# The last two output pieces of the W3 phase: read-back, vector add and plain store on the SP queue in place of the accumulating DMA

A Trainium2 kernel in raw Bass for eight cores, reviewed for correctness before it was run.

## The reference

~~~python
import numpy as np
import jax
import jax.numpy as jnp
def _softmax(x, axis=-1):
    return jax.nn.softmax(x, axis=axis)
def _gelu(x):
    return jax.nn.gelu(x, approximate=True)
def _silu(x):
    return jax.nn.silu(x)
def _sigmoid(x):
    return jax.nn.sigmoid(x)
def _layernorm(x, axis=-1, eps=1e-5):
    m = jnp.mean(x, axis=axis, keepdims=True)
    v = jnp.var(x, axis=axis, keepdims=True)
    return (x - m) / jnp.sqrt(v + eps)
def _scatter_add(tgt, idx, src, axis=0):
    return tgt.at[idx].add(src)
def _segment_sum(src, seg, n):
    return jax.ops.segment_sum(src, seg, n)
kernel_name = 'mk_prb_d1_jaxref_2048_968005'
def setup_inputs(seed: int = 0):
    np.random.seed(seed)
    _w = jnp.asarray
    def _L0_attn_setup():
        import jax, jax.numpy as jnp
        import numpy as np
        HIDDEN = 2048
        INTER = 4096
        KCONV = 4096
        DT_RANK = 128
        SSM_N = 16
        B_SZ, SEQ = (2, 4096)
        key = jax.random.key(seed)
        ks = jax.random.split(key, 8)
        s = 0.02
        return {'hidden_states': jax.random.normal(ks[0], (B_SZ, SEQ, HIDDEN), jnp.float32), 'W_in': jax.random.normal(ks[1], (2 * INTER, HIDDEN), jnp.float32) * s, 'conv_w': jax.random.normal(ks[2], (INTER, KCONV), jnp.float32) * s, 'W_x': jax.random.normal(ks[3], (DT_RANK + 2 * SSM_N, INTER), jnp.float32) * s, 'W_dt': jax.random.normal(ks[4], (INTER, DT_RANK), jnp.float32) * s, 'b_dt': jax.random.normal(ks[5], (INTER,), jnp.float32) * s, 'D': jnp.ones((INTER,), jnp.float32), 'W_out': jax.random.normal(ks[6], (HIDDEN, INTER), jnp.float32) * s}
    _L0_attn_in = _L0_attn_setup()
    def _L0_ffn_setup():
        import jax, jax.numpy as jnp
        import numpy as np
        B, P = (32, 256)
        DIMS = [2048, 4096, 4096, 2048]
        key = jax.random.key(seed)
        ks = jax.random.split(key, 7)
        def lin(k, fan_out, fan_in):
            s = 1.0 / np.sqrt(fan_in)
            return jax.random.uniform(k, (fan_out, fan_in), jnp.float32, -s, s)
        return {'classifier_input': jax.random.normal(ks[0], (B, P, DIMS[0]), jnp.float32), 'W1': lin(ks[1], DIMS[1], DIMS[0]), 'b1': jax.random.uniform(ks[2], (DIMS[1],), jnp.float32, -0.02, 0.02), 'W2': lin(ks[3], DIMS[2], DIMS[1]), 'b2': jax.random.uniform(ks[4], (DIMS[2],), jnp.float32, -0.02, 0.02), 'W3': lin(ks[5], DIMS[3], DIMS[2]), 'b3': jax.random.uniform(ks[6], (DIMS[3],), jnp.float32, -0.02, 0.02)}
    _L0_ffn_in = _L0_ffn_setup()
    _d = {
        "L0_attn_hidden_states": _L0_attn_in["hidden_states"],
        "L0_attn_W_in": _L0_attn_in["W_in"],
        "L0_attn_conv_w": _L0_attn_in["conv_w"],
        "L0_attn_W_x": _L0_attn_in["W_x"],
        "L0_attn_W_dt": _L0_attn_in["W_dt"],
        "L0_attn_b_dt": _L0_attn_in["b_dt"],
        "L0_attn_D": _L0_attn_in["D"],
        "L0_attn_W_out": _L0_attn_in["W_out"],
        "L0_ffn_W1": _L0_ffn_in["W1"],
        "L0_ffn_b1": _L0_ffn_in["b1"],
        "L0_ffn_W2": _L0_ffn_in["W2"],
        "L0_ffn_b2": _L0_ffn_in["b2"],
        "L0_ffn_W3": _L0_ffn_in["W3"],
        "L0_ffn_b3": _L0_ffn_in["b3"],
    }
    _x0 = _d["L0_attn_hidden_states"]
    _d["L0_attn_hidden_states"] = jax.random.normal(jax.random.fold_in(jax.random.key(seed), 1), (1, 8192, 2048), dtype=_x0.dtype)
    del _x0
    return _d
def reference(L0_attn_hidden_states, L0_attn_W_in, L0_attn_conv_w, L0_attn_W_x, L0_attn_W_dt, L0_attn_b_dt, L0_attn_D, L0_attn_W_out, L0_ffn_W1, L0_ffn_b1, L0_ffn_W2, L0_ffn_b2, L0_ffn_W3, L0_ffn_b3):
    def _L0_attn_ref(hidden_states, W_in, conv_w, W_x, W_dt, b_dt, D, W_out):
        import jax, jax.numpy as jnp
        import numpy as np
        HIDDEN = 2048
        INTER = 4096
        KCONV = 4096
        DT_RANK = 128
        SSM_N = 16
        B_SZ, SEQ = (2, 4096)
        xz = jnp.einsum('bsh,ih->bsi', hidden_states, W_in)
        x, z = jnp.split(xz, 2, axis=-1)
        x = jnp.einsum('bsk,ik->bsi', x, conv_w)
        x_proj = jnp.einsum('bsi,pi->bsp', x, W_x)
        delta_raw = x_proj[..., :DT_RANK]
        B = x_proj[..., DT_RANK:DT_RANK + SSM_N]
        C = x_proj[..., DT_RANK + SSM_N:]
        delta = jax.nn.softplus(jnp.einsum('bsr,ir->bsi', delta_raw, W_dt))
        y = x * D
        z = jax.nn.silu(z)
        return jnp.einsum('bsi,hi->bsh', y * z, W_out)
    def _L0_ffn_ref(classifier_input, W1, b1, W2, b2, W3, b3):
        import jax, jax.numpy as jnp
        import numpy as np
        B, P = (32, 256)
        DIMS = [2048, 4096, 4096, 2048]
        x = classifier_input
        x = jax.nn.relu(jnp.einsum('bpd,hd->bph', x, W1) + b1)
        x = jax.nn.relu(jnp.einsum('bpd,hd->bph', x, W2) + b2)
        out = jnp.einsum('bpd,od->bpo', x, W3) + b3
        return out
    x = L0_attn_hidden_states
    xn = _layernorm(x, axis=-1)
    x = x + _L0_attn_ref(xn, L0_attn_W_in, L0_attn_conv_w, L0_attn_W_x, L0_attn_W_dt, L0_attn_b_dt, L0_attn_D, L0_attn_W_out) + _L0_ffn_ref(xn, L0_ffn_W1, L0_ffn_b1, L0_ffn_W2, L0_ffn_b2, L0_ffn_W3, L0_ffn_b3)
    return x
~~~

## The kernel before

This version passed the check below.

Parts that the change does not touch are left out, as marked.

~~~python
import numpy as np
import ml_dtypes
from contextlib import ExitStack
import concourse.bass as bass
import concourse.mybir as mybir
from concourse.bass_utils import run_bass_kernel_spmd
F32 = mybir.dt.float32
F16 = mybir.dt.float16
BF16 = mybir.dt.bfloat16
AF = mybir.ActivationFunctionType
ALU = mybir.AluOpType
HID = 2048
INTER = 4096
SEQ = 8192
N_CORES = 8
TC = SEQ // N_CORES
NT = TC // 128
TH = 512
NPAIR = 16
NCH = 4
CW = 256
NRING = 7
BLK = {"11": 0, "22": 1, "12": 2, "21": 3}
FM = [
    dict(w="WX", nk=8, kind="copy", dst="X1S", src=None),
    dict(w="WZ", nk=8, kind="silu", dst="ZS", src=None),
    dict(w="W1", nk=8, kind="relu", bcol=0, dst="H1S", src=None),
    dict(w="WC", nk=16, kind="gate", dst="GS", src="X1S"),
    dict(w="W2", nk=16, kind="relu", bcol=32, dst="H2S", src="H1S"),
]
TM = [
    dict(w="WO", src="GS"),
    dict(w="W3", src="H2S"),
]
class Ctr:
    def __init__(self, name):
        self.name = name
        self.v = 0
        self.h = None
class Line:
    def __init__(self):
        self.ops = []
        self.met = {}
    def need(self, *toks):
        for t in toks:
            if t is None:
                continue
            c, v = t
            if self.met.get(c, 0) < v:
                self.met[c] = v
                self.ops.append(lambda e, c=c, v=v: e.wait_ge(c.h, v))
    def do(self, fn, c=None, n=1):
        if c is None:
            self.ops.append(fn)
            return None
        c.v += n
        self.ops.append(lambda e: fn(e).then_inc(c.h, n))
        return (c, c.v)
def build_program():
    nc = bass.Bass("TRN2", target_bir_lowering=False)
    dram = {}
    def din(name, shape, dt):
        dram[name] = nc.dram_tensor(name, shape, dt, kind="ExternalInput")
    din("X", [TC, HID], F32)
    for st in FM:
        din(st["w"], [128, NPAIR * 4 * st["nk"] * 128], F16)
    for st in TM:
        din(st["w"], [128, NCH * 4 * 16 * CW], F16)
    din("CONST", [128, 97], F32)
    din("IDH", [128, 128], BF16)
    din("BB3", [128, HID], F32)
    dram["OUT"] = nc.dram_tensor("OUT", [TC, HID], F32, kind="ExternalOutput")
    for name in ("X1S", "ZS", "H1S", "GS", "H2S"):
        dram[name] = nc.dram_tensor(name, [128, 4 * 16 * TH], BF16, kind="Internal")
    sp, pool, pe, dve, act = Line(), Line(), Line(), Line(), Line()
    ctrs = []
    def ctr(name):
        c = Ctr(name)
        ctrs.append(c)
        return c
    c_pe, c_act, c_dve, c_pool = ctr("pe"), ctr("act"), ctr("dve"), ctr("pool")
    c_wr = [ctr(f"wr{i}") for i in range(12)]
    c_wo = [ctr(f"wo{i}") for i in range(9)]
    c_xl = [ctr(f"xl{i}") for i in range(NT)]
    c_k = [ctr(f"k{i}") for i in range(2)]
    c_st = [ctr(f"st{i}") for i in range(3)]
    c_zl = [ctr(f"zl{i}") for i in range(3)]
    c_fl = [ctr(f"fl{i}") for i in range(7)]
    c_hl = [ctr(f"hl{i}") for i in range(4)]
    c_bx = [ctr(f"bx{i}") for i in range(2)]
    c_b3 = ctr("b3")
    c_rs = [ctr(f"rs{i}") for i in range(NRING)]
    with ExitStack() as ctx:
        def sb(name, cols, dt):
            return ctx.enter_context(nc.sbuf_tensor(name, [128, cols], dt))
        sF = sb("sF", 7 * 8192, BF16)
        sW = sb("sW", 9 * 4096, F16)
        sM = sb("sM", 5120, F32)
        sST = sb("sST", NT * 32, F32)
        sCN = sb("sCN", 97, F32)
        sID = sb("sID", 128, BF16)
        ps = [ctx.enter_context(nc.psum_tensor(f"ps{b}", [128, 512], F32)) for b in range(8)]
        for c in ctrs:
            c.h = ctx.enter_context(nc.semaphore(c.name))
        def f_at(slot, dt=BF16, lo=0, n=8192):
            ap = sF[:, slot * 8192 + lo:slot * 8192 + lo + n]
            return ap if dt == BF16 else ap.bitcast(dt)
        def f_f32(slot, half):
            return sF[:, slot * 8192 + half * 4096:slot * 8192 + (half + 1) * 4096].bitcast(F32)
        def e_buf(i):
            return sM[:, i * 512:(i + 1) * 512]
        def fbuf(i):
            return sM[:, 1024 + i * 512:1024 + (i + 1) * 512]
        def stg(i, q=None):
            ap = sM[:, 2048 + i * 1024:2048 + (i + 1) * 1024].bitcast(BF16)
            return ap if q is None else ap[:, q * 512:(q + 1) * 512]
        def ring(i):
            return sM[:, 1024 + i * 512:1024 + (i + 1) * 512]
        def b3_at(half):
            c0 = 1024 + NRING * 512 + half * CW
            return sM[:, c0:c0 + CW].unsqueeze(1).broadcast_to([128, 2, CW])
        def by_tiles(ap):
            return ap.rearrange("p (b i) -> p b i", b=2)
        tk_cn = act.do(lambda e: e.dma_start(sCN[:], dram["CONST"][:]), c_k[0], 16)
        tk_id = act.do(lambda e: e.dma_start(sID[:], dram["IDH"][:]), c_k[1], 16)
        def xt(j):
            if j < 6:
                return f_f32(4 + j // 2, j % 2)
            return sW[:, (j - 2) * 4096:(j - 1) * 4096].bitcast(F32)
        def xtm(j):
            return sM[:, (j % 4) * 1024:(j % 4 + 1) * 1024].bitcast(BF16)
        tk_x = {}
        tk_norm = {}
        def load_x(j):
            tk_x[j] = sp.do(lambda e: e.dma_start(xt(j), dram["X"][j * 128:(j + 1) * 128, :]),
                            c_xl[j], 16)
        pairs = [(si, p) for si in range(len(FM)) for p in range(NPAIR)]
        NG = len(pairs)
        gran = [None] * 18
        tk_wr = {}
        raw_at = {}
        def raw_base(g):
            nk = FM[pairs[g][0]]["nk"]
            return (g % 6) * 4096 if nk == 8 else ((g - 48) % 3) * 8192
        holder = [None] * 12
        next_w = [0]
        def load_ready(upto, ahead):
            while next_w[0] < min(NG, upto + 1 + ahead):
                g = next_w[0]
                n4 = 4 * FM[pairs[g][0]]["nk"] * 128
                places = range(raw_base(g) // 2048, (raw_base(g) + n4) // 2048)
                if any(holder[x] is not None and holder[x] > upto for x in places):
                    return
                load_w(g)
                for x in places:
                    holder[x] = g
                next_w[0] += 1
        def load_w(g):
            si, p = pairs[g]
            st = FM[si]
            nk = st["nk"]
            n = nk * 128
            base = raw_base(g)
            raw_at[g] = base
            g0, gn = base // 2048, 4 * n // 2048
            ci = 2 * (base // 4096)
            toks = [None, None]
            for a in ((1, 0) if g == 0 else (0, 1)):
                sp.need(*[gran[x] for x in range(g0 + a * gn // 2, g0 + (a + 1) * gn // 2)])
                c0 = (p * 4 + 2 * a) * n
                toks[a] = sp.do(
                    lambda e, a=a, c0=c0, base=base, n=n, w=st["w"]:
                    e.dma_start(sW[:, base + 2 * a * n:base + (2 * a + 2) * n],
                                dram[w][:, c0:c0 + 2 * n]),
                    c_wr[ci + a], 16)
            tk_wr[g] = toks
        def w_at(g, m):
            n = FM[pairs[g][0]]["nk"] * 128
            if m in (3, 7, 6, 4):
                c0 = raw_at[g] + {3: 0, 7: 1, 6: 2, 4: 3}[m] * n
            else:
                c0 = 24576 + (g % 2) * 6144 + {5: 0, 2: 1, 1: 2}[m] * 2048
            return c0, n
        tk_w = {}
        def w_op(line, c, out, a, b, sub):
            return line.do(lambda e: e.tensor_tensor(out, a, b, ALU.subtract if sub else ALU.add), c)
        def w_sum(g, m):
            c0, n = w_at(g, m)
            raw = [sW[:, raw_at[g] + i * n:raw_at[g] + (i + 1) * n] for i in range(4)]
            out = sW[:, c0:c0 + n]
            a, b, sub = {5: (0, 1, False), 2: (2, 3, False), 1: (0, 3, False),
                         6: (2, 0, True), 7: (1, 3, True)}[m]
            dve.need(tk_wr[g][0] if m == 5 else None, tk_wr[g][1] if m != 5 else None)
            if m in (5, 2, 1):
                dve.need(gran[c0 // 2048])
            else:
                dve.need(tk_w[(g, {6: 2, 7: 5}[m])], tk_w[(g, 1)])
            tk_w[(g, m)] = w_op(dve, c_dve, out, raw[a], raw[b], sub)
        form = {}
        form_tok = {}
        rawblk = {}
        def f_sum(si, m, out, a, b, sub, dt, nchunk, n, toks):
            got = []
            w = n // nchunk
            for i in range(nchunk):
                dve.need(*toks)
                o, x, y = (v[:, i * w:(i + 1) * w] for v in (out, a, b))
                got.append(w_op(dve, c_dve, o, x, y, sub))
            form[(si, m)] = out
            form_tok[(si, m)] = got
        tk_pe = {}
        def product(key, si, m, bank, g, extra):
# ... lines 213 to 216 left out
            ftok = form_tok[(si, m)]
            per = nk // len(ftok)
            if m in (3, 4):
                pe.need(tk_wr[g][0 if m == 3 else 1])
# ... lines 221 to 238 left out
        EVB = [4, 5, 6, 7]
        evac_of = {}
        ev_n = [0]
        def stats_dve(j):
            sbase = j * 32
            dve.need(tk_x[j])
            for q in range(4):
                t = dve.do(lambda e, q=q: e.bn_stats(sST[:, sbase + q * 6:sbase + q * 6 + 6],
                                                     xt(j)[:, q * 512:(q + 1) * 512]), c_dve)
            dve.need(t)
            return dve.do(lambda e: e.bn_aggr(sST[:, sbase + 24:sbase + 26],
                                              sST[:, sbase:sbase + 24]), c_dve)
        def rstd_act(j, tok):
            sbase = j * 32
# ... lines 253 to 267 left out
        def norm_halves(j):
            sbase = j * 32
            for q in (1, 0):
                dve.need(tk_rstd[j], tk_x[j], tk_tr[j - 4])
                tk_norm[j] = dve.do(lambda e, q=q: e.tensor_scalar(
                    xtm(j)[:, q * 1024:(q + 1) * 1024], xt(j)[:, q * 1024:(q + 1) * 1024],
                    sST[:, sbase + 24:sbase + 25], sST[:, sbase + 27:sbase + 28],
                    ALU.subtract, ALU.mult), c_dve)
                tk_half[(j, q)] = tk_norm[j]
        def negmean_dve(j):
            sbase = j * 32
            dve.need(tok_a[j])
            tk_neg[j] = dve.do(lambda e: e.tensor_scalar(
                sST[:, sbase + 29:sbase + 30], sST[:, sbase + 24:sbase + 25], -1.0, None, ALU.mult), c_dve)
        def nmr_act(j):
            sbase = j * 32
# ... lines 284 to 316 left out
        XN = {"22": (0, 0), "11": (0, 4096), "12": (2, 0), "21": (2, 4096)}
        def evac_tr(j, q, line):
            b, tok = tr_tok[(j, q)]
            blk = f"{q + 1}{j // 4 + 1}"
            s, lo = XN[blk]
            dst = f_at(s, F16, lo, 4096).rearrange("p (k t) -> p k t", k=8)[:, :, (j % 4) * 128:(j % 4 + 1) * 128]
            src = ps[b][:].bitcast(BF16).rearrange("p (k t) -> p k t", k=8)
            if line is dve:
                dve.need(tok)
                t = dve.do(lambda e: e.tensor_copy(dst, src), c_dve)
            else:
                act.need(tok)
                t = act.do(lambda e: e.activation(dst, src, AF.Copy, bias=0.0, scale=1.0), c_act)
            bank_tok[b] = evac_of[(j, q)] = t
            tk_evac.setdefault(blk, []).append(t)
        xn = {b: f_at(s, F16, lo, 4096) for b, (s, lo) in XN.items()}
        OUT1, OUT3, OUT4 = f_at(3, F16, 0, 4096), f_at(1, F16, 0, 4096), f_at(1, F16, 4096, 4096)
        def by_tile(ap, t):
            return ap.rearrange("p (k t) -> p k t", k=8)[:, :, t * 128:(t + 1) * 128]
        def tile_form(m, t):
            out, a, b, sub = {1: (OUT1, "11", "22", False), 3: (OUT3, "12", "22", True)}[m]
            dve.need(evac_of[(t, 0)] if m == 1 else evac_of[(t + 4, 0)], evac_of[(t + 4, 1)])
            tok = w_op(dve, c_dve, by_tile(out, t), by_tile(xn[a], t), by_tile(xn[b], t), sub)
            form[(0, m)], form_tok[(0, m)] = out, [tok]
        def S(j):
            tok_a[j] = stats_dve(j)
        def N(j):
            norm(j, dve, c_dve)
        def N_act(j):
            nmr_act(j)
# ... lines 347 to 431 left out
        def x_copy(j):
            rows = slice(j * 128, (j + 1) * 128)
            tk_xc[j] = act.do(lambda e: e.dma_start(dram["OUT"][rows, :], dram["X"][rows, :]), c_bx[j % 2], 16)
        tk_s2, tk_d, tk_e, tk_c22, tk_c11 = {}, {}, {}, {}, {}
        tk_o = {}
# ... lines 437 to 443 left out
        def snap_b(g):
            _, b, _ = banks(g)
            act.need(tk_pe[(g, 2)], tk_c11.get(g - 2), tk_o.get((g - 2, "11")), tk_c22.get(g - 2))
            tk_s2[g] = act.do(lambda e: e.activation(e_buf(g % 2), ps[b][:], AF.Copy, bias=0.0, scale=1.0), c_act)
        def make_d(g):
            a, _, _ = banks(g)
            dve.need(tk_s2[g], tk_pe[(g, 5)])
            tk_d[g] = dve.do(lambda e: e.tensor_tensor(e_buf(g % 2), ps[a][:], e_buf(g % 2), ALU.add), c_dve)
        def make_e(g):
            _, _, c = banks(g)
            dve.need(tk_d[g], tk_pe[(g, 1)])
            tk_e[g] = dve.do(lambda e: e.tensor_tensor(e_buf(g % 2), ps[c][:], e_buf(g % 2), ALU.subtract), c_dve)
        def bias_of(st, p, half):
            col = st["bcol"] + half * 16 + p
# ... lines 458 to 460 left out
        def free_stage(line, g):
            line.need(tk_store.get(g - 3))
        def emit_final(g, blk, src, tok):
            si, p = pairs[g]
            st = FM[si]
            half = int(blk[0]) - 1
            dst = stg(g % 3, BLK[blk])
            kind = st["kind"]
            if kind == "gate":
                dve.need(tok, tk_z[g])
                tk_o[(g, blk)] = dve.do(lambda e: e.scalar_tensor_tensor(
                    dst, src, d_of(p, half), dst, ALU.mult, ALU.mult), c_dve)
                return
            act.need(tok)
            free_stage(act, g)
            if kind == "copy":
                fn = lambda e: e.activation(dst, src, AF.Copy, bias=0.0, scale=1.0)
            elif kind == "silu":
                fn = lambda e: e.activation(dst, src, AF.Silu, bias=0.0, scale=1.0)
            else:
                fn = lambda e: e.activation(dst, src, AF.Relu, bias=bias_of(st, p, half), scale=1.0)
            tk_o[(g, blk)] = act.do(fn, c_act)
        def close(g, m):
# ... lines 484 to 495 left out
            else:
                out = e_buf(g % 2)
            t = dve.do(lambda e: e.tensor_tensor(out, ps[bank][:], e_buf(g % 2), ALU.add), c_dve)
            (tk_c22 if m == 6 else tk_c11)[g] = t
            if direct:
# ... lines 501 to 503 left out
        def store_pair(g):
            si, p = pairs[g]
            d = dram[FM[si]["dst"]][:, :].rearrange("p (b k t) -> p b k t", b=4, k=16)[:, :, p, :]
            pool.need(*[tk_o[(g, b)] for b in BLK])
            tk_store[g] = pool.do(
                lambda e: e.dma_start(d, stg(g % 3).rearrange("p (b t) -> p b t", b=4)), c_st[g % 3], 16)
            stored[FM[si]["dst"]] = [tk_store[x] for x in range(max(0, g - 2), g + 1)]
        def load_z(g):
            si, p = pairs[g]
            s = dram["ZS"][:, :].rearrange("p (b k t) -> p b k t", b=4, k=16)[:, :, p, :]
            pool.need(tk_store.get(g - 3), *stored["ZS"])
            tk_z[g] = pool.do(
                lambda e: e.dma_start(stg(g % 3).rearrange("p (b t) -> p b t", b=4), s), c_zl[g % 3], 16)
        SLOT = {3: {5: 4, 2: 5, 1: 0, 6: 6, 7: 3, 3: 1, 4: 2}}
# ... lines 518 to 521 left out
        SRC = {3: "X1S", 4: "H1S", 5: "GS", 6: "H2S"}
        LAND = {"22": 5, "11": 2, "12": 6, "21": 7}
        tk_raw = {}
        def load_blk(s, blk, toks, q=pool):
            slot = SLOT[s][LAND[blk]]
            c = c_fl[slot] if q is pool else c_hl[BLK[blk]]
            q.need(*toks)
            q.need(*stored[SRC[s]])
# ... lines 530 to 629 left out
            last = is_last(g)
            tail = last and si >= 2
            if tail and si >= 3:
                load_blk(s_next, "22", [tk_pe[(g, 5)]])
                load_blk(s_next, "11", [tk_pe[(g, 2)]])
            if tail and si == 2:
                load_blk(s_next, "21", [tk_pe[(g, 1)]])
            if g > 0:
                store_pair(g - 1)
            if tail and si >= 3:
                load_blk(s_next, "12", [tk_pe[(g, 3)]])
                load_blk(s_next, "21", [tk_pe[(g, 4)]])
            if si == 2 and p == 8:
                bg = [tk_norm[j] for j in range(6)]
                load_blk(3, "22", bg)
                load_blk(3, "11", bg)
                load_blk(3, "12", bg)
            if si == 4 and p % 2 == 0 and p < 16:
                x_copy(p // 2)
            if g + 1 < NG and FM[pairs[g + 1][0]]["kind"] == "gate":
                load_z(g + 1)
            if tail:
                new_forms(s_next, 5)
                new_forms(s_next, 2)
                if g + 1 < NG:
                    new_forms(s_next, 1, [tk_pe[(g, 1)]] if si >= 3 else [tk_pe[(g, 5)], tk_pe[(g, 2)]])
        L = NG - 1
        def slot_toks(i):
            return [gran[2 * i], gran[2 * i + 1]]
        base_of = {g: raw_at[g] // 4096 for g in (L - 2, L - 1, L)}
        order = [base_of[L - 2], base_of[L - 2] + 1, base_of[L - 1], base_of[L - 1] + 1, 6, 7, 8]
        late = [base_of[L], base_of[L] + 1]
        wslot = {}
        wtok = {}
        wfree = {}
        def o_at(i):
            return sW[:, i * 4096:(i + 1) * 4096]
        def o_load(si, c, key, slot):
            a, b = int(key[0]) - 1, int(key[1]) - 1
            c0 = ((c * 2 + a) * 2 + b) * 4096
            sp.need(*wfree[slot])
            wslot[(si, c, key)] = slot
            wtok[(si, c, key)] = sp.do(
                lambda e: e.dma_start(o_at(slot), dram[TM[si]["w"]][:, c0:c0 + 4096]), c_wo[slot], 16)
        def o_sum(si, c, m, slot=None):
            x, y, sub = {5: ("11", "12", False), 2: ("21", "22", False), 1: ("11", "22", False),
                         6: ("21", "11", True), 7: ("12", "22", True)}[m]
            ax, ay = o_at(wslot[(si, c, x)]), o_at(wslot[(si, c, y)])
            toks = [wtok[(si, c, x)], wtok[(si, c, y)]]
            if slot is None:
                slot = wslot[(si, c, x)]
                toks += [wtok[(si, c, {6: 2, 7: 5}[m])][-1], wtok[(si, c, 1)][-1]]
            else:
                toks += wfree[slot]
            out = o_at(slot)
            wslot[(si, c, m)] = slot
            got = []
            for i in range(2):
                dve.need(*toks)
                got.append(w_op(dve, c_dve, out[:, i * 2048:(i + 1) * 2048], ax[:, i * 2048:(i + 1) * 2048],
                                ay[:, i * 2048:(i + 1) * 2048], sub))
            wtok[(si, c, m)] = got
        a_l, b_l, c_l = banks(L)
        a_k, b_k, c_k = banks(L - 1)
        OB = {"A": [6, 7], "B": [a_k, b_k], "C": [c_k, c_l]}
        ob_tok = {6: [], 7: [], a_k: [tk_c22[L - 1]], b_k: [tk_c11[L - 1]], c_k: [tk_e[L - 1]], c_l: [tk_e[L]]}
        e_start = []
        def o_product(si, c, m, extra):
            s = 5 + si
            bs = OB[{5: "A", 3: "A", 6: "A", 2: "B", 4: "B", 7: "B", 1: "C"}[m]]
            key = {3: "11", 4: "22"}.get(m, m)
            w = o_at(wslot[(si, c, key)])
            wt = wtok[(si, c, key)]
            wts = wt if isinstance(wt, list) else [wt]
            lhs = form[(s, m)]
            ftok = form_tok[(s, m)]
            per = 16 // len(ftok)
            wper = 16 // len(wts)
            for u in range(2):
                pe.need(*extra(u))
                for tp in (2 * u, 2 * u + 1):
                    lo = (tp % 2) * CW
                    for k in range(16):
                        if tp == 0 and k % per == 0:
                            pe.need(ftok[k // per])
                        if tp == 0 and k % wper == 0:
                            pe.need(wts[k // wper])
                        last = k == 15
                        start = m in (5, 2, 1) and k == 0 and tp % 2 == 0
                        def mm(e, tp=tp, k=k, start=start, last=last, bank=bs[u], lo=lo):
                            return e.matmul(ps[bank][:, lo:lo + CW],
                                            lhs[:, k * TH + tp * 128:k * TH + (tp + 1) * 128],
                                            w[:, k * CW:(k + 1) * CW], start=start, stop=last,
                                            skip_group_check=True)
                        t = pe.do(mm, c_pe if last and tp % 2 == 1 else None)
                tk_pe[("o", si, c, m, u)] = t
            wfree[wslot[(si, c, key)]] = [t]
        ot = {}
        items = [(si, c, m, u) for si in range(2) for c in range(NCH) for m in (3, 4, 6, 7) for u in range(2)]
        tk_ro, tk_rst = {}, {}
        def place(name, si, c, m, u):
            ih, th = {3: (0, 1), 4: (1, 0), 6: (1, 1), 7: (0, 0)}[m]
            r0 = th * 512 + u * 256
            c0 = ih * 1024 + c * CW
            return dram[name][r0:r0 + 256, c0:c0 + CW].rearrange("(b p) i -> p b i", b=2)
        def r_store(n):
            si, c, m, u = items[n]
            i = n % NRING
            pool.need(tk_ro[n], tk_rst.get(n - 32))
            if n == 0:
                pool.need(tk_xc[6], tk_xc[7])
            dst = place("OUT", si, c, m, u)
            tk_rst[n] = pool.do(lambda e: e.dma_start(dst, ring(i).rearrange("p (b i) -> p b i", b=2),
                                                      accum_op=ALU.add), c_rs[i], 16)
        def o_snap(si, c, u):
            act.need(tk_pe[("o", si, c, 2, u)], ot.get(("c11", u)))
            if (si, c) == (0, 0):
                act.need(*e_start)
            ot[("s2", u)] = act.do(lambda e: e.activation(e_buf(u), ps[OB["B"][u]][:], AF.Copy,
                                                          bias=0.0, scale=1.0), c_act)
        def o_d(si, c, u):
            dve.need(ot[("s2", u)], tk_pe[("o", si, c, 5, u)])
            ot[("d", u)] = dve.do(lambda e: e.tensor_tensor(e_buf(u), ps[OB["A"][u]][:], e_buf(u), ALU.add), c_dve)
        def o_e(si, c, u):
            dve.need(ot[("d", u)], tk_pe[("o", si, c, 1, u)])
            ot[("e", u)] = dve.do(lambda e: e.tensor_tensor(e_buf(u), ps[OB["C"][u]][:], e_buf(u),
                                                            ALU.subtract), c_dve)
        def ring_free(line, n):
            if n < NRING:
                line.need(*e_start, *[tk_store[x] for x in (L, L - 1, L - 2)])
            else:
                line.need(tk_rst[n - NRING])
        b3_used = []
        tk_b3 = {}
        def b3_load(c):
            sp.need(*(b3_used[-1:] or [*e_start, *[tk_store[x] for x in (L, L - 1, L - 2)]]))
            c0 = 1024 + NRING * 512
            src = dram["BB3"][:, :].rearrange("p (h n i) -> p h n i", h=2, n=NCH)[:, :, c, :]
            tk_b3[c] = sp.do(lambda e: e.dma_start(sM[:, c0:c0 + 2 * CW].rearrange("p (h i) -> p h i", h=2), src),
                             c_b3, 16)
        def o_close(n):
            si, c, m, u = items[n]
            r = ring(n % NRING)
            bank = ps[OB["A" if m in (3, 6) else "B"][u]][:]
            tok = tk_pe[("o", si, c, m, u)]
            half = {3: 0, 4: 1, 6: 1, 7: 0}[m]
            if m in (3, 4) and si == 0:
                act.need(tok)
                ring_free(act, n)
                tk_ro[n] = act.do(lambda e: e.activation(r, bank, AF.Copy, bias=0.0, scale=1.0), c_act)
                return
            if m in (3, 4):
                dve.need(tok, tk_b3[c])
                ring_free(dve, n)
                tk_ro[n] = dve.do(lambda e: e.tensor_tensor(by_tiles(r), by_tiles(bank), b3_at(half), ALU.add), c_dve)
                return
            base, bt = e_buf(u), ot[("e", u)]
            if si == 1:
                if m == 6:
                    ring_free(dve, n)
                base = r if m == 6 else e_buf(u)
                dve.need(ot[("e", u)], tk_b3[c], ot.get(("c22", u)) if m == 7 else None)
                bt = dve.do(lambda e: e.tensor_tensor(by_tiles(base), by_tiles(e_buf(u)), b3_at(half), ALU.add), c_dve)
                b3_used.append(bt)
            dve.need(tok, bt)
            ring_free(dve, n)
            tk_ro[n] = dve.do(lambda e: e.tensor_tensor(r, bank, base, ALU.add), c_dve)
            ot[({6: "c22", 7: "c11"}[m], u)] = tk_ro[n]
        for i in range(9):
            wfree[i] = [t for t in slot_toks(i) if t is not None]
        def o_prepare(si, c, slots, then=lambda key: None):
            for key, s in zip(("11", "12", "21", "22"), slots[:4]):
                o_load(si, c, key, s)
                then(key)
            return slots[4:7]
        chunks = [(si, c) for si in range(2) for c in range(NCH)]
        sum_slots = {}
        def refresh(slots):
            for s in slots:
                wfree[s] = [t for t in slot_toks(s) if t is not None]
        refresh(order)
        sum_slots[0] = o_prepare(0, 0, order)
        o_sum(0, 0, 5, sum_slots[0][0])
        new_forms(5, 1, [tk_pe[(L, 1)]])
        o_sum(0, 0, 2, sum_slots[0][1])
        o_sum(0, 0, 1, sum_slots[0][2])
        def finish_pairs():
            phase_c(L)
            close(L, 6)
            new_forms(5, 3, [tk_pe[(L, 6)]])
            close(L, 7)
            store_pair(L)
            refresh(late)
            e_start.extend(t for g in (L - 1, L) for t in (tk_c22[g], tk_c11[g], tk_o[(g, "22")], tk_o[(g, "11")]))
        def phase_oa(x):
            si, c = chunks[x]
            def free_of(which, key):
                return lambda u: ob_tok[OB[which][u]] if x == 0 else [ot[(key, u)]]
            o_product(si, c, 5, free_of("A", "c22"))
            o_product(si, c, 2, free_of("B", "c11"))
            if x == 0:
                finish_pairs()
            o_product(si, c, 1, free_of("C", "e"))
        def close_items(x, which):
            for i in which:
                o_close(8 * x + i)
                r_store(8 * x + i)
        for x, (si, c) in enumerate(chunks):
            s = 5 + si
            n0 = 8 * x
            phase_oa(x)
            if si == 1:
                b3_load(c)
            for u in range(2):
                o_snap(si, c, u)
                o_d(si, c, u)
            if x == 0:
                new_forms(5, 4, [tk_pe[(L, 7)]])
            for u in range(2):
                o_e(si, c, u)
            if c == 0:
                new_forms(s, 6)
            o_sum(si, c, 6)
            o_product(si, c, 3, lambda u: [ot[("d", u)]])
            o_product(si, c, 4, lambda u: [ot[("s2", u)]])
            nxt = x + 1 < len(chunks)
            switch = c == NCH - 1 and si == 0
            if nxt:
                mine = [wslot[(si, c, k)] for k in (5, 2, 1, "11", "22")]
                if x == 0:
                    spare = late
                slots = spare + mine
                after = {}
                if switch:
                    after = {"12": ("22", 5), "21": ("11", 2)}
                sum_slots[x + 1] = o_prepare(*chunks[x + 1], slots, lambda key: [
                    load_blk(6, blk, [tk_pe[("o", si, c, m, 1)]], sp) for blk, m in [after[key]]] if key in after else None)
                if switch:
                    load_blk(6, "12", [tk_pe[("o", si, c, 3, 1)]], sp)
                    load_blk(6, "21", [tk_pe[("o", si, c, 4, 1)]], sp)
            if c == 0:
                close_items(x, (0, 1))
                o_sum(si, c, 7)
                new_forms(s, 7)
                close_items(x, (2, 3))
            else:
                o_sum(si, c, 7)
                close_items(x, (0, 1, 2, 3))
            if switch:
                new_forms(6, 5)
                new_forms(6, 2)
                new_forms(6, 1, [tk_pe[("o", si, c, 1, 1)]])
            if nxt:
                o_sum(*chunks[x + 1], 5, sum_slots[x + 1][0])
            o_product(si, c, 6, lambda u: [tk_ro[n0 + u]])
            o_product(si, c, 7, lambda u: [tk_ro[n0 + 2 + u]])
            spare = [wslot[(si, c, 6)], wslot[(si, c, 7)]]
            close_items(x, (4, 5))
            if nxt:
                o_sum(*chunks[x + 1], 2, sum_slots[x + 1][1])
            close_items(x, (6, 7))
            if switch:
                new_forms(6, 3, [tk_pe[("o", si, c, 6, 1)]])
            if nxt:
                o_sum(*chunks[x + 1], 1, sum_slots[x + 1][2])
            if switch:
                new_forms(6, 4, [tk_pe[("o", si, c, 7, 1)]])
        for n in range(len(items) - NRING, len(items)):
            pool.need(tk_rst[n])
        block = ctx.enter_context(nc.Block())
        @block.sync
        def _(e):
            for fn in sp.ops:
                fn(e)
        @block.gpsimd
        def _(e):
            for fn in pool.ops:
                fn(e)
        @block.tensor
        def _(e):
            for fn in pe.ops:
                fn(e)
        @block.vector
        def _(e):
            for fn in dve.ops:
                fn(e)
        @block.scalar
        def _(e):
            for fn in act.ops:
                fn(e)
    return nc
def _stage_pairs(W, nk):
    return np.ascontiguousarray(
        W.reshape(2, 16, 128, 2, nk, 128).transpose(5, 1, 0, 3, 4, 2).reshape(128, 16 * 4 * nk * 128)
    ).astype(np.float16)
def _stage_chunks(W):
    return np.ascontiguousarray(
        W.reshape(2, NCH, CW, 2, 16, 128).transpose(5, 1, 0, 3, 4, 2).reshape(128, NCH * 4 * 16 * CW)
    ).astype(np.float16)
def kernel(**inputs):
    X = np.asarray(inputs["L0_attn_hidden_states"], np.float32).reshape(SEQ, HID)
    W_in = np.asarray(inputs["L0_attn_W_in"], np.float32)
    conv_w = np.asarray(inputs["L0_attn_conv_w"], np.float32)
    W_out = np.asarray(inputs["L0_attn_W_out"], np.float32)
    D = np.asarray(inputs["L0_attn_D"], np.float32)
    W1 = np.asarray(inputs["L0_ffn_W1"], np.float32)
    b1 = np.asarray(inputs["L0_ffn_b1"], np.float32)
    W2 = np.asarray(inputs["L0_ffn_W2"], np.float32)
    b2 = np.asarray(inputs["L0_ffn_b2"], np.float32)
    W3 = np.asarray(inputs["L0_ffn_W3"], np.float32)
    b3 = np.asarray(inputs["L0_ffn_b3"], np.float32)
    _unused = (inputs["L0_attn_W_x"], inputs["L0_attn_W_dt"],
               inputs["L0_attn_b_dt"])
    del _unused
    consts = np.zeros((128, 97), np.float32)
    consts[:, 96] = 1e-5
    consts[:, 0:32] = b1.reshape(32, 128).T
    consts[:, 32:64] = b2.reshape(32, 128).T
    consts[:, 64:96] = D.reshape(32, 128).T
    shared = {
        "WX": _stage_pairs(W_in[:INTER], 8), "WZ": _stage_pairs(W_in[INTER:], 8),
        "W1": _stage_pairs(W1, 8), "WC": _stage_pairs(conv_w, 16), "W2": _stage_pairs(W2, 16),
        "WO": _stage_chunks(W_out), "W3": _stage_chunks(W3),
        "CONST": consts, "IDH": np.eye(128, dtype=np.float32).astype(ml_dtypes.bfloat16),
        "BB3": np.ascontiguousarray(np.broadcast_to(b3, (128, HID))),
    }
    nc = build_program()
    in_maps = []
    for c in range(N_CORES):
        in_maps.append({"X": np.ascontiguousarray(X[c * TC:(c + 1) * TC]), **shared})
    res = run_bass_kernel_spmd(nc, in_maps, core_ids=list(range(N_CORES)))
    out = np.concatenate([np.asarray(r["OUT"]) for r in res.results], axis=0)
    return out.reshape(1, SEQ, HID).astype(np.float32)
~~~

## The change

The kernel ends on accumulating DMAs issued from the Pool queue, whose completion is exposed at the tail. For the last two of the 64 output items, the change fetches the current OUT piece early into the ring slot with an SP load and adds it, together with the bias and the base buffer, on the vector engine. It then adds the last PSUM product and writes the finished piece with a plain SP store. Two new semaphore pairs, `c_res` and `c_end`, track the load and the final store.

~~~diff
--- before.py
+++ after.py
@@ -88,8 +88,10 @@
     c_fl = [ctr(f"fl{i}") for i in range(7)]
     c_hl = [ctr(f"hl{i}") for i in range(4)]
     c_bx = [ctr(f"bx{i}") for i in range(2)]
     c_b3 = ctr("b3")
+    c_res = [ctr(f"res{i}") for i in range(2)]
+    c_end = [ctr(f"end{i}") for i in range(2)]
     c_rs = [ctr(f"rs{i}") for i in range(NRING)]
     with ExitStack() as ctx:
         def sb(name, cols, dt):
             return ctx.enter_context(nc.sbuf_tensor(name, [128, cols], dt))
@@ -731,11 +733,24 @@
             ih, th = {3: (0, 1), 4: (1, 0), 6: (1, 1), 7: (0, 0)}[m]
             r0 = th * 512 + u * 256
             c0 = ih * 1024 + c * CW
             return dram[name][r0:r0 + 256, c0:c0 + CW].rearrange("(b p) i -> p b i", b=2)
+        def is_end(n):
+            return n >= len(items) - 2
+        tk_res = {}
+        def res_load(n):
+            si, c, m, u = items[n]
+            sp.need(tk_rst[n - 32], tk_rst[n - NRING])
+            src = place("OUT", si, c, m, u)
+            tk_res[n] = sp.do(lambda e: e.dma_start(by_tiles(ring(n % NRING)), src), c_res[u], 16)
         def r_store(n):
             si, c, m, u = items[n]
             i = n % NRING
+            if is_end(n):
+                sp.need(tk_ro[n])
+                dst = place("OUT", si, c, m, u)
+                tk_rst[n] = sp.do(lambda e: e.dma_start(dst, by_tiles(ring(i))), c_end[u], 16)
+                return
             pool.need(tk_ro[n], tk_rst.get(n - 32))
             if n == 0:
                 pool.need(tk_xc[6], tk_xc[7])
             dst = place("OUT", si, c, m, u)
@@ -790,8 +805,12 @@
                 base = r if m == 6 else e_buf(u)
                 dve.need(ot[("e", u)], tk_b3[c], ot.get(("c22", u)) if m == 7 else None)
                 bt = dve.do(lambda e: e.tensor_tensor(by_tiles(base), by_tiles(e_buf(u)), b3_at(half), ALU.add), c_dve)
                 b3_used.append(bt)
+                if is_end(n):
+                    dve.need(bt, tk_res[n])
+                    bt = dve.do(lambda e: e.tensor_tensor(r, r, e_buf(u), ALU.add), c_dve)
+                    base = r
             dve.need(tok, bt)
             ring_free(dve, n)
             tk_ro[n] = dve.do(lambda e: e.tensor_tensor(r, bank, base, ALU.add), c_dve)
             ot[({6: "c22", 7: "c11"}[m], u)] = tk_ro[n]
@@ -831,8 +850,10 @@
                 finish_pairs()
             o_product(si, c, 1, free_of("C", "e"))
         def close_items(x, which):
             for i in which:
+                if is_end(8 * x + i):
+                    res_load(8 * x + i)
                 o_close(8 * x + i)
                 r_store(8 * x + i)
         for x, (si, c) in enumerate(chunks):
             s = 5 + si
@@ -894,9 +915,9 @@
                 o_sum(*chunks[x + 1], 1, sum_slots[x + 1][2])
             if switch:
                 new_forms(6, 4, [tk_pe[("o", si, c, 7, 1)]])
         for n in range(len(items) - NRING, len(items)):
-            pool.need(tk_rst[n])
+            (sp if is_end(n) else pool).need(tk_rst[n])
         block = ctx.enter_context(nc.Block())
         @block.sync
         def _(e):
             for fn in sp.ops:
~~~

## The check

The check is the build for the chip, then a run in the instruction-level simulator with its race detector on. The run must end, and the outputs must be finite and agree with the reference within bounds. The ways it can end:

A. it passes
B. a data race: two accesses to the same memory (SBUF, PSUM or DRAM) that nothing orders, a PSUM bank conflict among them
C. a semaphore race: a wait that different increments can meet, or an increment or clear that is not ordered with a wait and can change what the wait sees
D. deadlock or hang: instructions wait on each other for ever, whether the build finds the cycle, the simulator stops, or the run times out
E. NaN or inf turns up in an output or on the way
F. wrong values: finite, but they differ from the reference by more than the check allows
G. a read of memory that was never written or still holds another tile's data, or an access out of bounds
H. the build refuses the kernel: no space, an operand or instruction that the hardware rules do not allow, or a check of the builder such as low-precision accumulation
I. the chip stops the program with an error

## The review, before the run

**Counts.** `items` has 2·4·4·2 = 64 entries, so `is_end` selects n = 62 and 63: si = 1, c = 3, m = 7, u = 0 and 1. Their ring slots are 62 % 7 = 6 and 63 % 7 = 0. The previous users of those slots are n = 55 and 56. The earlier writers of the same OUT pieces are n = 30 and 31.

**DRAM order: safe.** `sp.need(tk_rst[n - 32], tk_rst[n - NRING])` puts the load after the earlier accumulate. That accumulate follows all `x_copy` DMAs through Pool's wait on `tk_xc[6], tk_xc[7]`. Item 62 covers rows 0–255, columns 768–1023. Item 58 shares those rows but uses columns 1792–2047, so the bytes are disjoint.

**Semaphores: safe.** `tk_rst[30]` is `c_rs[2]` ≥ 80, `tk_rst[55]` is `c_rs[6]` ≥ 128 and `tk_rst[56]` is `c_rs[0]` ≥ 144. Increments on one ring semaphore are serialised by `ring_free`. `c_res[u]` and `c_end[u]` each receive one increment of 16. The kernel uses about 66 semaphores, and the closing loop waits on SP for 62 and 63.

**Deadlock: none.** SP runs load 62, waits for `tk_ro[62]`, stores 62, then loads 63. DVE needs `tk_res[63]` only after it has produced `tk_ro[62]`.

**Shapes: safe.** Both sides of the new DMAs are [128, 2, 256] fp32 with a contiguous last dimension. The in-place add starts both inputs at partition 0.

**Ring slot in `o_close`: least trusted.** As the lines read, the bias add writes `e_buf(u)`, then DVE waits for `tk_res[n]` and adds `e_buf(u)` into `r`. But the bias add is recorded as

`lambda e: e.tensor_tensor(by_tiles(base), by_tiles(e_buf(u)), b3_at(half), ALU.add)`

and `Line.do` only appends it. It runs in `for fn in dve.ops: fn(e)`, after `o_close` has returned. `base` is a closure variable, looked up at that later time. Before the change nothing rebound `base` after this lambda was made. The new block ends with `base = r`, so for n = 62 and 63 the earlier lambda also sees `r`.

The instructions actually emitted for an end item are:
1. `r = e_buf + b3`, after waits on `ot[("e", u)]`, `tk_b3[c]` and `c22` only.
2. A wait on the bias add and `tk_res[n]`, then `r = r + e_buf`.
3. A wait on PE and `tk_rst[n-7]`, then `r = bank + r`.

Instruction 1 writes the ring slot with no wait on `tk_res[n]` and none on `tk_rst[n - NRING]`. The SP load writes the same 512 columns and does not wait for that DVE instruction. Nothing orders these two writes. Item 55's Pool DMA also reads slot 6, and DVE has not waited for it: `ring_free` comes only before instruction 3, and the latest earlier DVE wait was for `tk_rst[54]`, on another semaphore. No PE or b3 token carries that ordering either.

For n = 63 the overlap can be real in time. SP issues its load after `tk_ro[62]`, and DVE's bias add follows the same instruction directly.

**Values.** These would be wrong as well. If the load lands first, instruction 1 erases the read-back, and the piece becomes 2·e + b3 + bank, without X and the attention part. If the load lands last, b3 is lost. The race detector should report the unordered accesses during the run, before any output comparison. A detector that missed them would leave wrong values.

**Numerics otherwise.** An fp32 add on DVE replaces an fp32 accumulate, which is harmless. Every byte read has been written, so no NaN is expected.

A 3%, B 80%, C 2%, D 1%, E 1%, F 11%, G 1%, H 1%, I 0%.

Forecast: B.

## The result

The version failed with a data race.

~~~text
RaceCondition: Single-core race (core 0)
WRITE(sM) without proper synchronization with prior op WRITE(sM) that updates res0 to 16, but this WRITE only waited on res0 >= 0. The prior op is SDMA packets on HWDGE queue of SP (qSPDynamicHW) engines 0,1,2,3,4,5,6,7,8,9,10,11,12,13,14,15 (#208 on engine 0).
Prior Instruction I-378 :  SP DMACopy out=[dt.float32@sM_set+4096:[[5120, 128], [256, 2], [1, 256]]] in=[dt.float32@OUT_set+768:[[2048, 128], [262144, 2], [1, 256]]] queue=qSPDynamicHW mode=Copy oob_is_err=True cce_op=AluOpType.bypass single_packet=False ant_dge_precooked=True  update:S[res0]+=16
Current Instruction I-13757 : DVE TensorTensor out=[dt.float32@sM_set+4096:[[5120, 128], [1, 512]]] in=[dt.float32@sM_set:[[5120, 128], [1, 512]], dt.float32@sM_set+4608:[[5120, 128], [0, 2], [1, 256]]] op=AluOpType.add  update:S[dve]++1
~~~

## The repair

A later version passed the same check. Against the failing version:

~~~diff
--- before.py
+++ after.py
@@ -798,19 +798,19 @@
                 ring_free(dve, n)
                 tk_ro[n] = dve.do(lambda e: e.tensor_tensor(by_tiles(r), by_tiles(bank), b3_at(half), ALU.add), c_dve)
                 return
             base, bt = e_buf(u), ot[("e", u)]
             if si == 1:
                 if m == 6:
                     ring_free(dve, n)
                 base = r if m == 6 else e_buf(u)
                 dve.need(ot[("e", u)], tk_b3[c], ot.get(("c22", u)) if m == 7 else None)
-                bt = dve.do(lambda e: e.tensor_tensor(by_tiles(base), by_tiles(e_buf(u)), b3_at(half), ALU.add), c_dve)
+                bt = dve.do(lambda e, base=base: e.tensor_tensor(by_tiles(base), by_tiles(e_buf(u)), b3_at(half), ALU.add), c_dve)
                 b3_used.append(bt)
                 if is_end(n):
                     dve.need(bt, tk_res[n])
                     bt = dve.do(lambda e: e.tensor_tensor(r, r, e_buf(u), ALU.add), c_dve)
                     base = r
             dve.need(tok, bt)
             ring_free(dve, n)
             tk_ro[n] = dve.do(lambda e: e.tensor_tensor(r, bank, base, ALU.add), c_dve)
             ot[({6: "c22", 7: "c11"}[m], u)] = tk_ro[n]
~~~

## Why

The fault is a Python closure that picks up a variable after it was rebound. The bias add in `o_close` is recorded as `lambda e: e.tensor_tensor(by_tiles(base), by_tiles(e_buf(u)), b3_at(half), ALU.add)`. `Line.do` only stores it in `self.ops`, and it is called in `for fn in dve.ops:`, after `o_close` has returned. `base` is looked up then. The change adds `base = r` below the lambda for `is_end(n)`, so the stored bias add uses `r` instead of `e_buf(u)`.

The tool message shows this operand for operand.
- The DVE output `sM_set+4096` is `ring(6)`, since 1024 + 6·512 = 4096.
- The inputs are `sM_set` at column 0, which is `e_buf(0)`, and `sM_set+4608`, which is `b3_at(0)`, since 1024 + 7·512 = 4608.
- The instruction is therefore the bias add of an item with m = 7 (`half` is 0), u = 0 and ring slot 6, and its output should have been `e_buf(0)`.

The prior instruction is the SP DMA from `OUT_set+768` into the same columns, with `S[res0]+=16`. Column 768 is 3·256, so this is c = 3 with ih = 0, row 0. That is `res_load(62)`: of the 64 items, 62 and 63 are the m = 7 items of the last chunk, and 62 % 7 = 6.

In code order, `close_items` records the load on SP first. `o_close` then records on DVE a wait for `ot[("e", u)]`, `tk_b3[c]` and `c22`, and then the bias add. Only after that comes `dve.need(bt, tk_res[n])`. That placement is right for a bias add that writes `e_buf(u)`. It is too late for one that writes the ring slot, so DVE had waited for `res0 >= 0` only, as the message says.

The values follow from the code, but no output was compared in the failing run. If the load has landed, the bias add replaces the read-back by e + b3. The next add makes 2·e + b3 and the last one adds the PSUM bank, so X and the attention part are lost. If the load lands after the bias add, b3 is lost.

The repair is one line: `lambda e, base=base:` fixes the value when the lambda is made. The bias add writes `e_buf(u)` again. The existing `dve.need(bt, tk_res[n])` then stands before the item's first DVE access to the ring slot, and the `base = r` below it no longer reaches back. The final add `e.tensor_tensor(r, bank, base, ALU.add)` still reads `base` late, but there `r` is the value wanted, so it needs no such binding. The diff adds no wait. The repair restores both the order and the arithmetic, and does more than silence the detector. The later version passed the same check, output comparison included.

Two things stay open. The failing run stopped at item 62, so item 63 was not reported; by the code it has the same fault. In the failing version the bias add also had no wait for `tk_rst[n - NRING]`, the store that reads the slot for item 55. The message does not mention that pair, and the evidence does not show whether the detector would have reported it.

## On a chip

Yes, it would do harm: the emitted instructions overwrite the read-back or lose b3, so the last two pieces would hold wrong finite values whichever write lands last. This rests on the code, and on the Trainium skill's architecture overview, which says that engines run in parallel and are ordered only by semaphores; no chip run is shown.

## The review in hindsight

The review named the cause and chose the right letter. The deciding step was to stop reading the lambda as it stands and ask when it runs: "`base` is a closure variable, looked up at that later time." From there it wrote out the three instructions that are really emitted and saw that the first writes the ring slot with "no wait on `tk_res[n]`". The tool reported exactly that pair, SP load against DVE bias add.

Its counts hold: items 62 and 63, slots 6 and 0, the ring semaphore values, about 66 semaphores.

Its remark on timing was right, but the forecast did not need it. It pointed to n = 63 as the place where the overlap "can be real in time", while the detector already reported item 62, where the load was the prior operation. The missing order is enough for a report; near coincidence is not needed.

## What to carry to other kernels

In a kernel that records lambdas and calls them later, check every free variable of each lambda for a rebinding further down the same function. A change that only adds an assignment below an old lambda can alter what that lambda emits; binding the value as a default argument (`base=base`) fixes it when it is recorded. When a race report names an output buffer that the source line does not seem to write, work out the column offset: here 4096 was the ring slot, where `e_buf(0)` was expected.
